# A change to a kernel

A Trainium2 kernel in raw Bass. Each change is traced through the code before it is run; then its result is given, and at the end why.

## The inputs

From the reference program:

~~~python
kernel_name = 'mk_early_fusion_d1_tok_img1024_r4_e7c503'
~~~

The reference program's inputs, by name, type and shape:

~~~text
x: float32 [32, 3, 224, 224]
txt: float32 [32, 128, 256]
L0_tok_W: float32 [256, 588]
L0_tok_b: float32 [256]
L0_attn_scale1: float32 [256]
L0_attn_scale2: float32 [256]
L0_attn_gamma: float32 [256]
L0_attn_qkv_w: float32 [768, 256]
L0_attn_proj_w: float32 [256, 256]
L0_attn_proj_b: float32 [256]
L0_attn_conv1_w: float32 [512, 256]
L0_attn_conv1_b: float32 [512]
L0_attn_conv2_w: float32 [256, 512]
L0_attn_conv2_b: float32 [256]
L0_ffn_W_fc: float32 [1024, 256]
L0_ffn_ln_w: float32 [1024]
L0_ffn_ln_b: float32 [1024]
L0_ffn_W_proj: float32 [256, 1024]
~~~

## The kernel

This version passes the check below. Parts that the changes do not touch are left out, as marked.

~~~python
import numpy as np
from contextlib import ExitStack
import concourse.bass as bass
from concourse import mybir
P = 128
BATCHES = 32
GRID, PATCH, CHANNELS = 16, 14, 3
PATCHES = GRID * GRID
PIXELS = CHANNELS * PATCH * PATCH
TEXT = 128
TOKENS = PATCHES + TEXT
TILES = TOKENS // P
IMAGE_TILES = PATCHES // P
DIM = 256
GROUPS = DIM // P
HEADS, HEAD = 16, 16
GROUP_HEADS = P // HEAD
HIDDEN = 512
HIDDEN_TILES = HIDDEN // P
WIDE = 1024
WIDE_TILES = WIDE // P
PAIRS = WIDE_TILES // 2
FULL = PIXELS // P
REST = PIXELS - FULL * P
LN_EPS = 1e-5
RMS_EPS = 1e-6
WEIGHT_SCALE = 64.0
KV_SCALE = 1.0 / 64
Q_SCALE = 16384.0
OUT_SCALE = 8.0
GELU_SCALE = 16.0
ATTN_SCALE = OUT_SCALE * WEIGHT_SCALE
MLP_SCALE = GELU_SCALE * WEIGHT_SCALE
RMS_FACTOR = (DIM ** 0.5 + RMS_EPS) / DIM ** 0.5
DEN_EPS = 1e-6 * Q_SCALE * KV_SCALE
FIRST_LOOPED, LAST_LOOPED = 4, 29
def build(nc, image, text, tok_w, tok_b, columns, rows, qkv_w, proj_w, conv1_w, conv2_w, fc_w,
          ffn_w, out):
    fp32, fp16, bf16 = mybir.dt.float32, mybir.dt.float16, mybir.dt.bfloat16
    ALU, ACT, AX = mybir.AluOpType, mybir.ActivationFunctionType, mybir.AxisListType
    out_v = out.rearrange("b (t p) e -> b p t e", p=P)
    ctx = ExitStack()
    with ctx:
        def sb(name, shape, dt=fp32):
            return ctx.enter_context(nc.sbuf_tensor(name, shape, dt))
        def sem(name):
            return ctx.enter_context(nc.semaphore(name))
        tok_hi, tok_lo = (sb(f"tok_{s}", [P, FULL + 1, DIM], fp16) for s in ("hi", "lo"))
        qkv_hi, qkv_lo = (sb(f"qkv_{s}", [P, GROUPS, 3 * DIM], fp16) for s in ("hi", "lo"))
        proj_hi, proj_lo = (sb(f"proj_{s}", [P, GROUPS, DIM], fp16) for s in ("hi", "lo"))
        conv1_hi, conv1_lo = (sb(f"conv1_{s}", [P, GROUPS, HIDDEN], fp16) for s in ("hi", "lo"))
        conv2_hi, conv2_lo = (sb(f"conv2_{s}", [P, HIDDEN_TILES, DIM], fp16) for s in ("hi", "lo"))
# ... lines 53 to 69 left out
        rows_all = sb("rows_all", [P, 3 * DIM])
        gamma_all, proj_b_all, conv2_b_all = (rows_all[:, n * DIM:(n + 1) * DIM] for n in range(3))
        tok_raw = sb("tok_raw", [P, FULL + 1, DIM])
        qkv_raw = sb("qkv_raw", [P, GROUPS, 3 * DIM])
        proj_raw = sb("proj_raw", [P, GROUPS, DIM])
        bias_rest = sb("bias_rest", [P, DIM])
        bias_part = sb("bias_part", [P, DIM], bf16)
        absolute_sum = sb("absolute_sum", [P, 2])
        ones_f = sb("ones_f", [P, P])
        threshold = sb("threshold", [P, 2, 3])
        pixels = [sb(f"pixels{p}", [P, FULL + 1, PATCHES]) for p in range(2)]
        pixels_hi, pixels_lo = (sb(f"pixels_{s}", [P, FULL + 1, PATCHES], fp16) for s in ("hi", "lo"))
        h = [sb(f"h{p}", [P, TILES, DIM]) for p in range(2)]
# ... lines 83 to 89 left out
        aT_hi, aT_lo = (sb(f"aT_{s}", [P, GROUPS, TOKENS], fp16) for s in ("hi", "lo"))
# ... lines 91 to 95 left out
        q_hi, q_lo = (sb(f"q_{s}", [P, GROUPS, TOKENS], fp16) for s in ("hi", "lo"))
        kv = sb("kv", [P, GROUPS, P + GROUP_HEADS])
        kv_hi, kv_lo = (sb(f"kv_{s}", [P, GROUPS, P + GROUP_HEADS], fp16) for s in ("hi", "lo"))
# ... lines 99 to 101 left out
        readT_hi, readT_lo = (sb(f"readT_{s}", [P, GROUPS, TOKENS], fp16) for s in ("hi", "lo"))
        x1 = sb("x1", [P, TILES, DIM])
        unread1 = sb("unread1", [P, TILES, DIM], bf16)
        squares1 = sb("squares1", [P, TILES])
        rms = sb("rms", [P, TILES])
# ... lines 107 to 109 left out
        xT_hi, xT_lo = (sb(f"xT_{s}", [P, GROUPS, TOKENS], fp16) for s in ("hi", "lo"))
        hid = sb("hid", [P, HIDDEN_TILES, TOKENS])
        hid_hi, hid_lo = (sb(f"hid_{s}", [P, HIDDEN_TILES, TOKENS], fp16) for s in ("hi", "lo"))
        h2 = sb("h2", [P, TILES, DIM])
        h2s = [sb(f"h2s{p}", [P, TILES, DIM]) for p in range(2)]
        stats2 = sb("stats2", [P, TILES, 6])
        mv2 = sb("mv2", [P, TILES, 2])
        var2 = sb("var2", [P, TILES])
        rstd2 = sb("rstd2", [P, TILES])
        hn = sb("hn", [P, TILES, DIM])
        hT_hi, hT_lo = (sb(f"hT_{s}", [P, GROUPS, TOKENS], fp16) for s in ("hi", "lo"))
        g = sb("g", [P, WIDE_TILES, TOKENS])
        g_square = sb("g_square", [P, WIDE_TILES, TOKENS])
        g_part, square_part = (sb(f"{s}_part", [P, 2, TOKENS]) for s in ("g", "square"))
        g_total, square_total = (sb(f"{s}_total", [P, TOKENS]) for s in ("g", "square"))
        g_mean = sb("g_mean", [P, TILES])
        g_minus_mean = sb("g_minus_mean", [P, TILES])
        g_square_mean = sb("g_square_mean", [P, TILES])
        g_mean_square = sb("g_mean_square", [P, TILES])
        g_var = sb("g_var", [P, TILES])
        g_rstd = sb("g_rstd", [P, TILES])
        gw_hi, gw_lo = (sb(f"gw_{s}", [P, WIDE_TILES, TOKENS], fp16) for s in ("hi", "lo"))
# ... lines 132 to 135 left out
        RAW = GROUPS * WIDE
# ... lines 137 to 140 left out
        unread_abs = [x[:, 0:RAW] for x in (gw_hi_flat, gw_lo_flat)]
        below = gw_hi_flat[:, 0:RAW]
        hid_flat = hid[:, :, :].rearrange("p n f -> p (n f)")
        ln_b_wide, ln_w_wide = (x[:, 0:WIDE].rearrange("p (n f) -> p n f", n=WIDE_TILES) for x in (hid_flat, fc_raw))
        BANK = 512
        A, B, C, D = (ctx.enter_context(nc.psum_tensor(f"pair_{s}", [P, 2 * BANK], fp32)) for s in "ABCD")
        def by_token(pair):
            return pair[:, 0:TILES * DIM].rearrange("p (t e) -> p t e", t=TILES)
        def by_channel(pair):
            return pair[:, :].rearrange("p (g n) -> p g n", g=2)[:, :, 0:TOKENS]
# ... lines 151 to 157 left out
        ND = P + GROUP_HEADS
# ... lines 159 to 164 left out
        sums_ps = C[:, BANK + DIM:BANK + DIM + 2 * TILES]
# ... lines 166 to 185 left out
        pe_sums = sem("pe_sums")
# ... lines 187 to 190 left out
        act_g, act_g_square = ([sem(f"act_{s}{j}") for j in range(PAIRS)] for s in ("g", "g_square"))
# ... lines 192 to 206 left out
        pool_g_part, pool_square_part = ([None] + [sem(f"pool_{s}_part{j}") for j in range(1, PAIRS)]
                                         for s in ("g", "square"))
        pool_g_total, pool_square_total = (sem(f"pool_{s}_total") for s in ("g", "square"))
        def reached(engine, semaphore, count):
            if not isinstance(count, int) or count > 0:
                engine.wait_ge(semaphore, count)
        class Step:
            def __init__(self, pair, parity):
                self.looped = not isinstance(pair, int)
                step = 2 * pair + parity
                self.parity = parity
                self.embed, self.attn, self.mlp, self.ffn, self.fetch = (
                    step + d if self.looped or 0 <= step + d < BATCHES else None
                    for d in (1, 0, -1, -2, 2))
                if self.looped:
                    self.pair = pair
                else:
                    self.pair = step // 2
        def run(engine, body, ahead=None):
            for step in range(-1, FIRST_LOOPED):
                if ahead and step in ahead:
                    ahead[step]()
                body(Step(step // 2, step % 2))
            with engine.Fori(FIRST_LOOPED // 2, (LAST_LOOPED + 1) // 2) as pair:
                for parity in range(2):
                    body(Step(pair, parity))
            for step in range(LAST_LOOPED + 1, BATCHES + 2):
                body(Step(step // 2, step % 2))
        block = ctx.enter_context(nc.Block())
        @block.sync
        def _(sp):
            def fetch_pixels(parity, b):
                sp.dma_start(pixels[parity][:, 0:FULL, :],
                             image[b, 0:FULL * P, :].rearrange("(n p) f -> p n f", p=P)
                             ).then_inc(pixels_loaded[parity], 16)
                sp.dma_start(pixels[parity][0:REST, FULL, :],
                             image[b, FULL * P:PIXELS, :]).then_inc(pixels_loaded[parity], 16)
            sp.dma_start(tok_raw[:, 0:FULL, :], tok_w[0:FULL * P, :].rearrange("(n p) f -> p n f", p=P)
                         ).then_inc(tok_loaded, 16)
            sp.wait_ge(ones_row_set, 1)
            sp.dma_start(tok_raw[0:REST, FULL, :], tok_w[FULL * P:PIXELS, :]).then_inc(tok_loaded, 16)
            sp.dma_start(tok_raw[REST:REST + 1, FULL, :], tok_b[None, :]).then_inc(tok_loaded, 16)
            fetch_pixels(0, 0)
            fetch_pixels(1, 1)
            sp.dma_start(fc_raw.rearrange("p (n f) -> p n f", n=GROUPS),
                         fc_w.rearrange("(n p) f -> p n f", p=P)).then_inc(fc_loaded, 16)
            sp.dma_start(ffn_raw.rearrange("p (n f) -> p n f", n=WIDE_TILES),
                         ffn_w.rearrange("(n p) f -> p n f", p=P)).then_inc(ffn_loaded, 16)
            def body(s):
                if s.embed is not None:
                    p = 1 - s.parity
                    reached(sp, dve_hx, s.embed - 1)
                    sp.dma_start(h[p][:, IMAGE_TILES, :], text[s.embed, :, :]).then_inc(text_loaded[p], 16)
                if s.fetch is not None and not (isinstance(s.fetch, int) and s.fetch < 2):
                    reached(sp, act_pixels, s.fetch - 1)
                    reached(sp, dve_pixels, s.fetch - 1)
                    fetch_pixels(s.parity, s.fetch)
                if s.ffn is not None:
                    for t in range(TILES):
                        reached(sp, dve_result[t], s.ffn + 1)
                    sp.dma_start(out_v[s.ffn, :, :, :], result[s.parity][:, :, :]).then_inc(stored[s.parity], 16)
            run(sp, body)
            for p in range(2):
                sp.wait_ge(stored[p], 16 * (BATCHES // 2))
        @block.gpsimd
        def _(pool):
            G = nc.gpsimd
# ... lines 274 to 277 left out
            G.memset(attn_scale[:, :], ATTN_SCALE)
            G.memset(ones_f[:, :], 1.0)
            G.memset(ones_bf[:, :], 1.0)
            G.memset(attn_bias[:, :], 0.0)
            G.memset(v[:, :, :, P:P + 1], 1.0).then_inc(pool_chain, 1)
            pool.wait_ge(pool_chain, 1)
            G.affine_select(out=identity[:, :], in_=identity[:, :], compare_op=ALU.not_equal, fill=1.0,
# ... lines 285 to 291 left out
            G.tensor_copy(block_mask[:, :, :], head_mask[:, :, None].to_broadcast([P, GROUP_HEADS, HEAD])
                          ).then_inc(setup_done, 1)
            def power(dst, src, n, done):
                return G.tensor_tensor(dst, src, minus_half[:, 0:n], ALU.pow).then_inc(done, 1)
            def body(s):
                def add_pair(src, part, done, ready, j):
                    b = s.ffn
                    reached(pool, ready[j], b + 1)
                    if j == 1:
                        reached(pool, ready[0], b + 1)
                        first = src[:, 0:2, :]
                    else:
                        reached(pool, done[j - 1], b + 1)
                        first = part[:, :, :]
                    G.tensor_tensor(part[:, :, :], first, src[:, 2 * j:2 * j + 2, :], ALU.add).then_inc(done[j], 1)
                def add_halves(part, total, parts_done, done):
                    b = s.ffn
                    reached(pool, parts_done[PAIRS - 1], b + 1)
                    reached(pool, pe_sums, b)
                    G.tensor_tensor(total[:, :], part[:, 0, :], part[:, 1, :], ALU.add).then_inc(done, 1)
                def add_g(j):
                    if j == 1:
                        reached(pool, pool_g_total, s.ffn)
                    add_pair(g, g_part, pool_g_part, act_g, j)
                def add_square(j):
                    if j == 1:
                        reached(pool, pool_square_total, s.ffn)
                    add_pair(g_square, square_part, pool_square_part, act_g_square, j)
# ... lines 320 to 322 left out
                if s.mlp is not None:
                    b = s.mlp
                    reached(pool, dve_mv2, b + 1)
                    G.tensor_tensor(var2[:, :], mv2[:, :, 1], eps[:, 0:TILES], ALU.add).then_inc(pool_var2, 1)
                    reached(pool, pool_var2, b + 1)
                    reached(pool, dve_hn, b)
# ... lines 329 to 336 left out
                    reached(pool, dve_mv1, b + 1)
                    reached(pool, dve_a, b)
                    power(rstd1[:, 0:TILES], mv1[:, :, 1], TILES, pool_rstd1)
                if s.ffn is not None:
                    add_square(3)
                    add_halves(square_part, square_total, pool_square_part, pool_square_total)
                if s.embed is not None:
                    b, p = s.embed, 1 - s.parity
                    G.tensor_tensor(var1[:, :], mv1[:, :, 1], eps[:, 0:TILES], ALU.add).then_inc(pool_var1, 1)
                    reached(pool, pool_var1, b + 1)
                    power(rstd1[:, TILES:2 * TILES], var1[:, :], TILES, pool_rstd1_eps)
# ... lines 348 to 356 left out
                    G.tensor_tensor(ratio[p][:, :], ratio_part[:, TILES:2 * TILES], attn_scale[:, 0:TILES],
                                    ALU.mult).then_inc(pool_ratio, 1)
                if s.ffn is not None:
                    b = s.ffn
                    reached(pool, dve_g_means, b + 1)
                    G.tensor_tensor(g_mean_square[:, :], g_mean[:, :], g_mean[:, :], ALU.mult).then_inc(pool_g_mean_square, 1)
                    reached(pool, pool_g_mean_square, b + 1)
                    G.tensor_tensor(g_var[:, :], g_square_mean[:, :], g_mean_square[:, :],
                                    ALU.subtract).then_inc(pool_g_var, 1)
                    reached(pool, pool_g_var, b + 1)
                    for t in range(TILES):
                        reached(pool, dve_result[t], b)
                    power(g_rstd[:, :], g_var[:, :], TILES, pool_g_rstd)
                if s.attn is not None:
                    b = s.attn
                    reached(pool, act_squares1, b + 1)
                    reached(pool, dve_xn, b)
                    power(rms[:, :], squares1[:, :], TILES, pool_rms)
                if s.mlp is not None:
                    b = s.mlp
                    reached(pool, dve_h2, b + 1)
# ... lines 378 to 387 left out
            def shift_known():
                pool.wait_ge(shift_ready, 1)
            run(pool, body, {1: shift_known})
        @block.vector
        def _(dve):
            V = nc.vector
            links = [0]
            def link(ins):
                links[0] += 1
                ins.then_inc(setup_chain, 1)
                dve.wait_ge(setup_chain, links[0])
            def split(hi, lo, src):
                link(V.tensor_copy(hi, src))
                link(V.tensor_tensor(lo, src, hi, ALU.subtract))
# ... lines 402 to 404 left out
            def embedding_weights():
                dve.wait_ge(tok_loaded, 16 * 3)
                link(V.tensor_scalar(tok_raw[:, :, :], tok_raw[:, :, :], WEIGHT_SCALE, None, ALU.mult))
                split(tok_hi[:, :, :], tok_lo[:, :, :], tok_raw[:, :, :])
                V.memset(spacer[:, :], 0.0).then_inc(tok_ready, 1)
                dve.wait_ge(columns_loaded, 16)
                dve.wait_ge(qkv_loaded, 16)
                for i in range(GROUPS):
                    last = V.tensor_scalar(qkv_raw[:, i, :], qkv_raw[:, i, :], scale1_cols[:, i:i + 1],
# ... lines 414 to 464 left out
                dve.wait_ge(pe_shift, 1)
                V.tensor_copy(ln_weight_sum[:, :], D[:, DIM:2 * DIM])
                V.tensor_copy(ln_shift[:, :], D[:, 0:DIM]).then_inc(shift_ready, 1)
            def body(s):
                def low(dst, ps, hi, b, ready, war, war_count, done):
                    reached(dve, ready, b + 1)
                    reached(dve, war, war_count)
                    V.tensor_tensor(dst, ps, hi, ALU.subtract).then_inc(done, 1)
                def split_g(j):
                    b = s.ffn
                    reached(dve, act_g[j], b + 1)
                    reached(dve, pe_ffn[TILES - 1], b)
                    for n in (2 * j, 2 * j + 1):
                        last = V.tensor_scalar(gw_hi[:, n, :], g[:, n, :], ln_w_cols[:, n:n + 1], None, ALU.mult)
                    last.then_inc(dve_gw_hi[j], 1)
                    reached(dve, dve_gw_hi[j], b + 1)
                    for n in (2 * j, 2 * j + 1):
                        last = V.scalar_tensor_tensor(gw_lo[:, n, :], g[:, n, :], ln_w_cols[:, n:n + 1], gw_hi[:, n, :],
                                                      ALU.mult, ALU.subtract)
                    last.then_inc(dve_gw[j], 1)
                def means():
                    b = s.ffn
                    reached(dve, pe_sums, b + 1)
                    reached(dve, pool_g_var, b)
                    V.tensor_scalar(g_mean[:, :], sums_ps[:, 0:TILES], 1.0 / WIDE, None, ALU.mult)
                    V.tensor_scalar(g_minus_mean[:, :], sums_ps[:, 0:TILES], -1.0 / WIDE, None, ALU.mult)
                    V.tensor_scalar(g_square_mean[:, :], sums_ps[:, TILES:2 * TILES], 1.0 / WIDE, LN_EPS,
                                    ALU.mult, ALU.add).then_inc(dve_g_means, 1)
                    reached(dve, dve_g_means, b + 1)
                def centre(t):
                    b = s.ffn
                    reached(dve, pe_ffn[t], b + 1)
                    reached(dve, dve_result[t], b)
                    V.scalar_tensor_tensor(centred[:, t, :], ln_weight_sum[:, :], g_minus_mean[:, t:t + 1],
                                           ffn_ps[t], ALU.mult, ALU.add).then_inc(dve_centred[t], 1)
                def finish(t):
                    b, p = s.ffn, s.parity
                    reached(dve, dve_centred[t], b + 1)
                    reached(dve, pool_g_rstd, b + 1)
                    if t == 0:
                        reached(dve, pool_h2s, b + 1)
                        if s.looped:
                            dve.wait_ge(stored[p], 16 * (s.pair - 1))
                        elif s.pair > 1:
                            dve.wait_ge(stored[p], 16 * (s.pair - 1))
                    V.scalar_tensor_tensor(result[p][:, t, :], centred[:, t, :], g_rstd[:, t:t + 1], h2s[p][:, t, :],
                                           ALU.mult, ALU.add).then_inc(dve_result[t], 1)
                if s.embed is not None:
                    b, p = s.embed, 1 - s.parity
                    reached(dve, act_pixels, b + 1)
                    reached(dve, pe_tok, b)
                    V.tensor_tensor(pixels_lo[:, :, :], pixels[p][:, :, :], pixels_hi[:, :, :],
                                    ALU.subtract).then_inc(dve_pixels, 1)
                if s.attn is not None:
                    b = s.attn
                    reached(dve, act_k01, b + 1)
# ... lines 521 to 550 left out
                if s.attn is not None:
# ... lines 552 to 563 left out
                    reached(dve, dve_kv_hi, b + 1)
                    V.tensor_tensor(kv_lo[:, :, :], kv[:, :, :], kv_hi[:, :, :], ALU.subtract).then_inc(dve_kv, 1)
                if s.ffn is not None:
                    split_g(0)
# ... lines 568 to 581 left out
                    for t in range(TILES):
                        last = V.bn_aggr(mv2[:, t, :], stats2[:, t, :])
                    last.then_inc(dve_mv2, 1)
                if s.ffn is not None:
                    split_g(2)
                if s.attn is not None:
                    b = s.attn
                    reached(dve, pe_read, b + 1)
# ... lines 590 to 598 left out
                            read_ps[:, n, :, 0:P].rearrange("p t (a c) -> p t a c", c=HEAD),
                            z[:, n, :, :][:, :, :, None].to_broadcast([P, TILES, GROUP_HEADS, HEAD]), ALU.mult)
                    last.then_inc(dve_read, 1)
                if s.mlp is not None:
                    b = s.mlp
                    reached(dve, pool_rstd2, b + 1)
                    reached(dve, pe_hT, b)
                    for t in range(TILES):
                        last = V.tensor_scalar(hn[:, t, :], h2[:, t, :], mv2[:, t, 0:1], rstd2[:, t:t + 1],
                                               ALU.subtract, ALU.mult)
                    last.then_inc(dve_hn, 1)
                if s.ffn is not None:
                    split_g(3)
                if s.embed is not None:
                    b, p = s.embed, 1 - s.parity
                    reached(dve, act_h, b + 1)
                    dve.wait_ge(text_loaded[p], 16 * (s.pair + 1 if s.parity == 0 else s.pair + 2))
                    for t in range(TILES):
                        last = V.bn_stats(stats1[:, t, :], h[p][:, t, :])
# ... lines 618 to 631 left out
                        last = V.tensor_scalar(a[p][:, t, :], h[p][:, t, :], mv1[:, t, 0:1], rstd1[:, t:t + 1],
                                               ALU.subtract, ALU.mult)
                    last.then_inc(dve_a, 1)
                if s.attn is not None:
                    b, p = s.attn, s.parity
                    reached(dve, pe_attn, b + 1)
                    reached(dve, pool_ratio, b + 1)
                    reached(dve, act_squares1, b)
                    for t in range(TILES):
                        last = V.scalar_tensor_tensor(x1[:, t, :], a[p][:, t, :], ratio[p][:, t:t + 1],
                                                      attn_ps[:, t, :], ALU.mult, ALU.add)
                    last.then_inc(dve_x1, 1)
                if s.ffn is not None:
                    means()
                    centre(0)
                if s.embed is not None:
                    low(aT_lo[:, :, :], aT_ps, aT_hi[:, :, :], s.embed, act_aT, pe_q, s.embed, dve_aT)
                if s.attn is not None:
                    b, p = s.attn, s.parity
                    reached(dve, dve_x1, b + 1)
                    reached(dve, pool_hxb, b)
                    V.scalar_tensor_tensor(hx[:, :, :], x1[:, :, :], 1.0 / ATTN_SCALE, h[p][:, :, :], ALU.mult,
                                           ALU.add).then_inc(dve_hx, 1)
                if s.ffn is not None:
                    centre(1)
                    centre(2)
                if s.attn is not None:
                    b = s.attn
                    reached(dve, pool_rms, b + 1)
                    reached(dve, pe_xT, b)
                    for t in range(TILES):
                        last = V.tensor_scalar(xn[:, t, :], x1[:, t, :], rms[:, t:t + 1], DIM ** 0.5, ALU.mult, ALU.mult)
                    last.then_inc(dve_xn, 1)
                if s.ffn is not None:
                    for t in range(TILES):
                        finish(t)
            run(dve, body, {-1: embedding_weights, 0: attention_weights, 1: mlp_weights})
        @block.scalar
        def _(act):
            S = nc.scalar
            act.dma_start(cols_all[:, :], columns).then_inc(columns_loaded, 16)
            act.dma_start(qkv_raw[:, :, :], qkv_w.rearrange("(n p) f -> p n f", p=P)).then_inc(qkv_loaded, 16)
            act.dma_start(rows_all[:, :], rows.to_broadcast([P, 3 * DIM])).then_inc(rows_loaded, 16)
            act.dma_start(proj_raw[:, :, :], proj_w.rearrange("(n p) f -> p n f", p=P)).then_inc(proj_loaded, 16)
            act.dma_start(conv1_raw, conv1_w.rearrange("(n p) f -> p n f", p=P)).then_inc(conv1_loaded, 16)
            act.dma_start(conv2_raw, conv2_w.rearrange("(n p) f -> p n f", p=P)).then_inc(conv2_loaded, 16)
            def absolute_sums():
                act.wait_ge(fc_loaded, 16)
                act.wait_ge(ffn_loaded, 16)
                for n, raw in enumerate((fc_raw, ffn_raw)):
                    last = S.activation(unread_abs[n], raw, ACT.Abs, accum_out=absolute_sum[:, n:n + 1])
                last.then_inc(absolute_summed, 1)
                act.wait_ge(columns_loaded, 16)
            def body(s):
                def high(dst, ps, b, ready, war, war_count, done):
                    reached(act, ready, b + 1)
                    reached(act, war, war_count)
                    S.activation(dst, ps, ACT.Copy).then_inc(done, 1)
                def gelu(j):
                    b = s.ffn
                    reached(act, pe_g[j], b + 1)
                    reached(act, dve_gw[j], b)
                    reached(act, act_g_square[j], b)
                    reached(act, pool_g_part[max(j, 1)], b)
                    S.activation(g[:, 2 * j:2 * j + 2, :], g_ps[j], ACT.Gelu).then_inc(act_g[j], 1)
                def square(j):
                    b = s.ffn
                    reached(act, act_g[j], b + 1)
                    reached(act, pool_square_part[max(j, 1)], b)
                    S.activation(g_square[:, 2 * j:2 * j + 2, :], g[:, 2 * j:2 * j + 2, :],
                                 ACT.Square).then_inc(act_g_square[j], 1)
                if s.embed is not None:
                    b, p = s.embed, 1 - s.parity
                    act.wait_ge(pixels_loaded[p], 32 * (s.pair + 1 if s.parity == 0 else s.pair + 2))
                    reached(act, pe_tok, b)
                    S.activation(pixels_hi[:, :, :], pixels[p][:, :, :], ACT.Copy).then_inc(act_pixels, 1)
                if s.attn is not None:
                    b = s.attn
                    reached(act, pe_kv01, b + 1)
                    reached(act, act_k, b)
                    S.activation(k_square[:, 0:2, :], kv01_ps[:, :, 0:DIM], ACT.Square,
                                 scale=1.0 / WEIGHT_SCALE).then_inc(act_k01, 1)
                    reached(act, pe_kv2, b + 1)
                    S.activation(k_square[:, 2, :], kv2_ps[:, 0:DIM], ACT.Square,
                                 scale=1.0 / WEIGHT_SCALE).then_inc(act_k2, 1)
                if s.mlp is not None:
                    high(xT_hi[:, :, :], xT_ps, s.mlp, pe_xT, pe_hid23, s.mlp, act_xT)
# ... lines 719 to 755 left out
                                 ).then_inc(act_h, 1)
                if s.attn is not None:
                    high(readT_hi[:, :, :], readT_ps, s.attn, pe_readT, pe_attn, s.attn, act_readT)
                if s.embed is not None:
                    high(aT_hi[:, :, :], aT_ps, s.embed, pe_aT, pe_q, s.embed, act_aT)
                if s.attn is not None:
                    b = s.attn
                    reached(act, dve_x1, b + 1)
                    reached(act, pool_rms, b)
                    for t in range(TILES):
                        last = S.activation(unread1[:, t, :], x1[:, t, :], ACT.Square, accum_out=squares1[:, t:t + 1])
                    last.then_inc(act_squares1, 1)
            run(act, body, {0: absolute_sums})
        @block.tensor
        def _(pe):
            T = nc.tensor
            def ahead_of_embedding():
                pe.wait_ge(tok_ready, 1)
            def ahead_of_attention():
                pe.wait_ge(setup_done, 1)
                pe.wait_ge(absolute_summed, 1)
                T.matmul(D[:, 0:2], ones_f[:, :], absolute_sum[:, :], start=True, stop=True).then_inc(pe_absolute, 1)
                pe.wait_ge(qkv_ready, 1)
            def ahead_of_mlp():
                pe.wait_ge(ternary_ready, 1)
                pe.wait_ge(dve_readT, 1)
                for n in range(WIDE_TILES):
                    last = T.matmul(D[:, 0:DIM], ln_b_wide[:, n, :], ffn_q32[:, n, :], start=n == 0,
                                    stop=n == WIDE_TILES - 1)
                for n in range(WIDE_TILES):
                    last = T.matmul(D[:, DIM:2 * DIM], ln_w_wide[:, n, :], ffn_q32[:, n, :], start=n == 0,
                                    stop=n == WIDE_TILES - 1)
                last.then_inc(pe_shift, 1)
            def three(dst, pairs, bias=None):
                products = []
                for (s_hi, s_lo), (m_hi, m_lo) in pairs:
                    products += [(s_hi, m_hi), (s_hi, m_lo), (s_lo, m_hi)]
                if bias is not None:
                    products.append((ones_bf[:, :], bias))
                for n, (stationary, mov) in enumerate(products):
                    last = T.matmul(dst, stationary, mov, start=n == 0, stop=n == len(products) - 1)
                return last
            def tile(x, c, t):
                return x[:, c, t * P:(t + 1) * P]
            def turn(ps, src):
                for c in range(GROUPS):
                    for t in range(TILES):
                        last = T.transpose(ps[:, c, t * P:(t + 1) * P], src[:, t, c * P:(c + 1) * P], identity[:, :])
                return last
            def body(s):
                def keys_values(t, ps):
                    return three(ps, [((tile(aT_hi, c, t), tile(aT_lo, c, t)),
                                             (qkv_hi[:, c, DIM:], qkv_lo[:, c, DIM:])) for c in range(GROUPS)])
                def wide(j):
                    for half in range(2):
                        w = slice((2 * j + half) * P, (2 * j + half + 1) * P)
                        n = 0
                        for c in range(GROUPS):
                            for part in (hT_hi, hT_lo):
                                last = T.matmul(g_ps[j][:, half, :], fc_q[:, c, w], part[:, c, :], start=n == 0, stop=n == 3)
                                n += 1
                    last.then_inc(pe_g[j], 1)
                def narrow(t):
                    n = 0
                    for w in range(WIDE_TILES):
                        if t == 0 and w % 2 == 0:
                            reached(pe, dve_gw[w // 2], s.ffn + 1)
                        for part in (gw_hi, gw_lo):
                            last = T.matmul(ffn_ps[t], tile(part, w, t), ffn_q[:, w, :], start=n == 0,
                                            stop=n == 2 * WIDE_TILES - 1)
                            n += 1
                    last.then_inc(pe_ffn[t], 1)
                def sums():
                    reached(pe, pool_g_total, s.ffn + 1)
                    reached(pe, pool_square_total, s.ffn + 1)
                    for n, total in enumerate((g_total, square_total)):
                        for t in range(TILES):
                            at = n * TILES + t
                            last = T.matmul(sums_ps[:, at:at + 1], total[:, t * P:(t + 1) * P], ones_f[:, 0:1],
                                            start=True, stop=True)
                    last.then_inc(pe_sums, 1)
                if s.attn is not None:
                    b = s.attn
# ... lines 839 to 968 left out
                                     [((tile(readT_hi, c, t), tile(readT_lo, c, t)), (proj_hi[:, c, :], proj_lo[:, c, :]))
                                      for c in range(GROUPS)], bias=attn_bias[:, :])
                    last.then_inc(pe_attn, 1)
                if s.ffn is not None:
                    sums()
                if s.embed is not None:
                    b, p = s.embed, 1 - s.parity
                    reached(pe, dve_a, b + 1)
# ... lines 977 to 982 left out
                    if s.attn is not None:
                        reached(pe, dve_readT, s.attn + 1)
                    narrow(2)
            run(pe, body, {-1: ahead_of_embedding, 0: ahead_of_attention, 1: ahead_of_mlp})
_INS = ["image", "text", "tok_w", "tok_b", "columns", "rows", "qkv_w", "proj_w", "conv1_w", "conv2_w",
        "fc_w", "ffn_w"]
def kernel(x, txt, L0_tok_W, L0_tok_b, L0_attn_scale1, L0_attn_scale2, L0_attn_gamma, L0_attn_qkv_w,
# ... lines 990 to 1004 left out
    for name, array in zip(_INS, given):
        array = np.ascontiguousarray(array)
        arrays[f"in_{name}"] = array
        args.append(nc.dram_tensor(f"in_{name}", array.shape, mybir.dt.from_np(array.dtype),
                                   kind="ExternalInput").ap())
    out = nc.dram_tensor("out", (BATCHES, TOKENS, DIM), mybir.dt.float32, kind="ExternalOutput").ap()
# ... lines 1011 to 1014 left out
~~~

## The check

Each version is built for the chip and then run in the instruction-level simulator with its race detector on. The run must end, and the outputs must be finite and agree with the reference within bounds. A version can fail by a data race, a semaphore race, a deadlock, NaN or inf, wrong values, a read of memory that it has not written, or a refusal by the build. The simulator fills memory that was never written with NaN and refuses most reads of bytes that still belong to an earlier tile. The race detector takes semaphore waits and drains, with what follows from them, as order. Queue order serves between TensorE's matmuls and transposes, except in the row-tile case below; on another engine it does not order a compute instruction's write after an earlier compute instruction's read, whatever the distance. It also counts as data races, when nothing orders them, two engines on one PSUM bank and 32-partition quadrant, reads included; two matmuls from different row tiles of one tiling mode into one bank and quadrant; and two Pool instructions in which different Q7 cores both read or both write the same 16 partitions, the cores being counted from each operand's start partition. A wait on an engine's compute instruction covers its earlier compute instructions. Most reads of SBUF or PSUM bytes last written under another tensor's name are refused, padding included.

## Change 1, to the kernel above

~~~diff
--- before.py
+++ after.py
@@ -31,6 +31,7 @@
 GELU_SCALE = 16.0
 ATTN_SCALE = OUT_SCALE * WEIGHT_SCALE
 MLP_SCALE = GELU_SCALE * WEIGHT_SCALE
+SQUARE_SCALE = 1.0 / 16
 RMS_FACTOR = (DIM ** 0.5 + RMS_EPS) / DIM ** 0.5
 DEN_EPS = 1e-6 * Q_SCALE * KV_SCALE
 FIRST_LOOPED, LAST_LOOPED = 4, 29
@@ -70,12 +71,12 @@
         rows_all = sb("rows_all", [P, 3 * DIM])
         gamma_all, proj_b_all, conv2_b_all = (rows_all[:, n * DIM:(n + 1) * DIM] for n in range(3))
         tok_raw = sb("tok_raw", [P, FULL + 1, DIM])
-        qkv_raw = sb("qkv_raw", [P, GROUPS, 3 * DIM])
         proj_raw = sb("proj_raw", [P, GROUPS, DIM])
         bias_rest = sb("bias_rest", [P, DIM])
         bias_part = sb("bias_part", [P, DIM], bf16)
         absolute_sum = sb("absolute_sum", [P, 2])
         ones_f = sb("ones_f", [P, P])
+        ones_16 = sb("ones_16", [P, 2], fp16)
         threshold = sb("threshold", [P, 2, 3])
         pixels = [sb(f"pixels{p}", [P, FULL + 1, PATCHES]) for p in range(2)]
         pixels_hi, pixels_lo = (sb(f"pixels_{s}", [P, FULL + 1, PATCHES], fp16) for s in ("hi", "lo"))
@@ -122,6 +123,7 @@
         g_square = sb("g_square", [P, WIDE_TILES, TOKENS])
         g_part, square_part = (sb(f"{s}_part", [P, 2, TOKENS]) for s in ("g", "square"))
         g_total, square_total = (sb(f"{s}_total", [P, TOKENS]) for s in ("g", "square"))
+        total_hi, total_lo = (sb(f"total_{s}", [P, 2, TOKENS], fp16) for s in ("hi", "lo"))
         g_mean = sb("g_mean", [P, TILES])
         g_minus_mean = sb("g_minus_mean", [P, TILES])
         g_square_mean = sb("g_square_mean", [P, TILES])
@@ -141,6 +143,7 @@
         unread_abs = [x[:, 0:RAW] for x in (gw_hi_flat, gw_lo_flat)]
         below = gw_hi_flat[:, 0:RAW]
         hid_flat = hid[:, :, :].rearrange("p n f -> p (n f)")
+        qkv_raw = hid_flat.rearrange("p (n f) -> p n f", n=GROUPS)
         ln_b_wide, ln_w_wide = (x[:, 0:WIDE].rearrange("p (n f) -> p n f", n=WIDE_TILES) for x in (hid_flat, fc_raw))
         BANK = 512
         A, B, C, D = (ctx.enter_context(nc.psum_tensor(f"pair_{s}", [P, 2 * BANK], fp32)) for s in "ABCD")
@@ -207,6 +210,7 @@
         pool_g_part, pool_square_part = ([None] + [sem(f"pool_{s}_part{j}") for j in range(1, PAIRS)]
                                          for s in ("g", "square"))
         pool_g_total, pool_square_total = (sem(f"pool_{s}_total") for s in ("g", "square"))
+        act_total_hi, pool_total = ([sem(f"{s}{n}") for n in range(2)] for s in ("act_total_hi", "pool_total"))
         def reached(engine, semaphore, count):
             if not isinstance(count, int) or count > 0:
                 engine.wait_ge(semaphore, count)
@@ -278,6 +282,7 @@
             G.memset(attn_scale[:, :], ATTN_SCALE)
             G.memset(ones_f[:, :], 1.0)
             G.memset(ones_bf[:, :], 1.0)
+            G.memset(ones_16[:, :], 1.0)
             G.memset(attn_bias[:, :], 0.0)
             G.memset(v[:, :, :, P:P + 1], 1.0).then_inc(pool_chain, 1)
             pool.wait_ge(pool_chain, 1)
@@ -307,8 +312,12 @@
                 def add_halves(part, total, parts_done, done):
                     b = s.ffn
                     reached(pool, parts_done[PAIRS - 1], b + 1)
-                    reached(pool, pe_sums, b)
                     G.tensor_tensor(total[:, :], part[:, 0, :], part[:, 1, :], ALU.add).then_inc(done, 1)
+                def low_total(n):
+                    b = s.ffn
+                    reached(pool, act_total_hi[n], b + 1)
+                    G.tensor_tensor(total_lo[:, n, :], (g_total, square_total)[n][:, :], total_hi[:, n, :],
+                                    ALU.subtract).then_inc(pool_total[n], 1)
                 def add_g(j):
                     if j == 1:
                         reached(pool, pool_g_total, s.ffn)
@@ -337,11 +346,6 @@
                     reached(pool, dve_mv1, b + 1)
                     reached(pool, dve_a, b)
                     power(rstd1[:, 0:TILES], mv1[:, :, 1], TILES, pool_rstd1)
-                if s.ffn is not None:
-                    add_square(3)
-                    add_halves(square_part, square_total, pool_square_part, pool_square_total)
-                if s.embed is not None:
-                    b, p = s.embed, 1 - s.parity
                     G.tensor_tensor(var1[:, :], mv1[:, :, 1], eps[:, 0:TILES], ALU.add).then_inc(pool_var1, 1)
                     reached(pool, pool_var1, b + 1)
                     power(rstd1[:, TILES:2 * TILES], var1[:, :], TILES, pool_rstd1_eps)
@@ -357,6 +361,10 @@
                     G.tensor_tensor(ratio[p][:, :], ratio_part[:, TILES:2 * TILES], attn_scale[:, 0:TILES],
                                     ALU.mult).then_inc(pool_ratio, 1)
                 if s.ffn is not None:
+                    low_total(0)
+                    add_square(3)
+                    add_halves(square_part, square_total, pool_square_part, pool_square_total)
+                    low_total(1)
                     b = s.ffn
                     reached(pool, dve_g_means, b + 1)
                     G.tensor_tensor(g_mean_square[:, :], g_mean[:, :], g_mean[:, :], ALU.mult).then_inc(pool_g_mean_square, 1)
@@ -407,6 +415,7 @@
                 link(V.tensor_scalar(tok_raw[:, :, :], tok_raw[:, :, :], WEIGHT_SCALE, None, ALU.mult))
                 split(tok_hi[:, :, :], tok_lo[:, :, :], tok_raw[:, :, :])
                 V.memset(spacer[:, :], 0.0).then_inc(tok_ready, 1)
+                split_pixels(0, 0)
                 dve.wait_ge(columns_loaded, 16)
                 dve.wait_ge(qkv_loaded, 16)
                 for i in range(GROUPS):
@@ -465,6 +474,11 @@
                 dve.wait_ge(pe_shift, 1)
                 V.tensor_copy(ln_weight_sum[:, :], D[:, DIM:2 * DIM])
                 V.tensor_copy(ln_shift[:, :], D[:, 0:DIM]).then_inc(shift_ready, 1)
+            def split_pixels(b, p):
+                reached(dve, act_pixels, b + 1)
+                reached(dve, pe_tok, b)
+                V.tensor_tensor(pixels_lo[:, :, :], pixels[p][:, :, :], pixels_hi[:, :, :],
+                                ALU.subtract).then_inc(dve_pixels, 1)
             def body(s):
                 def low(dst, ps, hi, b, ready, war, war_count, done):
                     reached(dve, ready, b + 1)
@@ -488,7 +502,7 @@
                     reached(dve, pool_g_var, b)
                     V.tensor_scalar(g_mean[:, :], sums_ps[:, 0:TILES], 1.0 / WIDE, None, ALU.mult)
                     V.tensor_scalar(g_minus_mean[:, :], sums_ps[:, 0:TILES], -1.0 / WIDE, None, ALU.mult)
-                    V.tensor_scalar(g_square_mean[:, :], sums_ps[:, TILES:2 * TILES], 1.0 / WIDE, LN_EPS,
+                    V.tensor_scalar(g_square_mean[:, :], sums_ps[:, TILES:2 * TILES], 1.0 / (WIDE * SQUARE_SCALE ** 2), LN_EPS,
                                     ALU.mult, ALU.add).then_inc(dve_g_means, 1)
                     reached(dve, dve_g_means, b + 1)
                 def centre(t):
@@ -509,12 +523,6 @@
                             dve.wait_ge(stored[p], 16 * (s.pair - 1))
                     V.scalar_tensor_tensor(result[p][:, t, :], centred[:, t, :], g_rstd[:, t:t + 1], h2s[p][:, t, :],
                                            ALU.mult, ALU.add).then_inc(dve_result[t], 1)
-                if s.embed is not None:
-                    b, p = s.embed, 1 - s.parity
-                    reached(dve, act_pixels, b + 1)
-                    reached(dve, pe_tok, b)
-                    V.tensor_tensor(pixels_lo[:, :, :], pixels[p][:, :, :], pixels_hi[:, :, :],
-                                    ALU.subtract).then_inc(dve_pixels, 1)
                 if s.attn is not None:
                     b = s.attn
                     reached(dve, act_k01, b + 1)
@@ -582,8 +590,6 @@
                     for t in range(TILES):
                         last = V.bn_aggr(mv2[:, t, :], stats2[:, t, :])
                     last.then_inc(dve_mv2, 1)
-                if s.ffn is not None:
-                    split_g(2)
                 if s.attn is not None:
                     b = s.attn
                     reached(dve, pe_read, b + 1)
@@ -599,15 +605,8 @@
                             read_ps[:, n, :, 0:P].rearrange("p t (a c) -> p t a c", c=HEAD),
                             z[:, n, :, :][:, :, :, None].to_broadcast([P, TILES, GROUP_HEADS, HEAD]), ALU.mult)
                     last.then_inc(dve_read, 1)
-                if s.mlp is not None:
-                    b = s.mlp
-                    reached(dve, pool_rstd2, b + 1)
-                    reached(dve, pe_hT, b)
-                    for t in range(TILES):
-                        last = V.tensor_scalar(hn[:, t, :], h2[:, t, :], mv2[:, t, 0:1], rstd2[:, t:t + 1],
-                                               ALU.subtract, ALU.mult)
-                    last.then_inc(dve_hn, 1)
-                if s.ffn is not None:
+                if s.ffn is not None:
+                    split_g(2)
                     split_g(3)
                 if s.embed is not None:
                     b, p = s.embed, 1 - s.parity
@@ -632,6 +631,14 @@
                         last = V.tensor_scalar(a[p][:, t, :], h[p][:, t, :], mv1[:, t, 0:1], rstd1[:, t:t + 1],
                                                ALU.subtract, ALU.mult)
                     last.then_inc(dve_a, 1)
+                if s.mlp is not None:
+                    b = s.mlp
+                    reached(dve, pool_rstd2, b + 1)
+                    reached(dve, pe_hT, b)
+                    for t in range(TILES):
+                        last = V.tensor_scalar(hn[:, t, :], h2[:, t, :], mv2[:, t, 0:1], rstd2[:, t:t + 1],
+                                               ALU.subtract, ALU.mult)
+                    last.then_inc(dve_hn, 1)
                 if s.attn is not None:
                     b, p = s.attn, s.parity
                     reached(dve, pe_attn, b + 1)
@@ -641,9 +648,6 @@
                         last = V.scalar_tensor_tensor(x1[:, t, :], a[p][:, t, :], ratio[p][:, t:t + 1],
                                                       attn_ps[:, t, :], ALU.mult, ALU.add)
                     last.then_inc(dve_x1, 1)
-                if s.ffn is not None:
-                    means()
-                    centre(0)
                 if s.embed is not None:
                     low(aT_lo[:, :, :], aT_ps, aT_hi[:, :, :], s.embed, act_aT, pe_q, s.embed, dve_aT)
                 if s.attn is not None:
@@ -652,9 +656,6 @@
                     reached(dve, pool_hxb, b)
                     V.scalar_tensor_tensor(hx[:, :, :], x1[:, :, :], 1.0 / ATTN_SCALE, h[p][:, :, :], ALU.mult,
                                            ALU.add).then_inc(dve_hx, 1)
-                if s.ffn is not None:
-                    centre(1)
-                    centre(2)
                 if s.attn is not None:
                     b = s.attn
                     reached(dve, pool_rms, b + 1)
@@ -662,6 +663,12 @@
                     for t in range(TILES):
                         last = V.tensor_scalar(xn[:, t, :], x1[:, t, :], rms[:, t:t + 1], DIM ** 0.5, ALU.mult, ALU.mult)
                     last.then_inc(dve_xn, 1)
+                if s.ffn is not None:
+                    means()
+                    for t in range(TILES):
+                        centre(t)
+                if s.fetch is not None:
+                    split_pixels(s.fetch, s.parity)
                 if s.ffn is not None:
                     for t in range(TILES):
                         finish(t)
@@ -694,12 +701,18 @@
                     reached(act, act_g_square[j], b)
                     reached(act, pool_g_part[max(j, 1)], b)
                     S.activation(g[:, 2 * j:2 * j + 2, :], g_ps[j], ACT.Gelu).then_inc(act_g[j], 1)
+                def high_total(n):
+                    b = s.ffn
+                    reached(act, (pool_g_total, pool_square_total)[n], b + 1)
+                    reached(act, pe_sums, b)
+                    S.activation(total_hi[:, n, :], (g_total, square_total)[n][:, :], ACT.Copy
+                                 ).then_inc(act_total_hi[n], 1)
                 def square(j):
                     b = s.ffn
                     reached(act, act_g[j], b + 1)
                     reached(act, pool_square_part[max(j, 1)], b)
                     S.activation(g_square[:, 2 * j:2 * j + 2, :], g[:, 2 * j:2 * j + 2, :],
-                                 ACT.Square).then_inc(act_g_square[j], 1)
+                                 ACT.Square, scale=SQUARE_SCALE).then_inc(act_g_square[j], 1)
                 if s.embed is not None:
                     b, p = s.embed, 1 - s.parity
                     act.wait_ge(pixels_loaded[p], 32 * (s.pair + 1 if s.parity == 0 else s.pair + 2))
@@ -756,6 +769,8 @@
                                  ).then_inc(act_h, 1)
                 if s.attn is not None:
                     high(readT_hi[:, :, :], readT_ps, s.attn, pe_readT, pe_attn, s.attn, act_readT)
+                if s.ffn is not None:
+                    high_total(0)
                 if s.embed is not None:
                     high(aT_hi[:, :, :], aT_ps, s.embed, pe_aT, pe_q, s.embed, act_aT)
                 if s.attn is not None:
@@ -765,6 +780,8 @@
                     for t in range(TILES):
                         last = S.activation(unread1[:, t, :], x1[:, t, :], ACT.Square, accum_out=squares1[:, t:t + 1])
                     last.then_inc(act_squares1, 1)
+                if s.ffn is not None:
+                    high_total(1)
             run(act, body, {0: absolute_sums})
         @block.tensor
         def _(pe):
@@ -826,13 +843,13 @@
                             n += 1
                     last.then_inc(pe_ffn[t], 1)
                 def sums():
-                    reached(pe, pool_g_total, s.ffn + 1)
-                    reached(pe, pool_square_total, s.ffn + 1)
-                    for n, total in enumerate((g_total, square_total)):
+                    for n in range(2):
+                        reached(pe, pool_total[n], s.ffn + 1)
                         for t in range(TILES):
                             at = n * TILES + t
-                            last = T.matmul(sums_ps[:, at:at + 1], total[:, t * P:(t + 1) * P], ones_f[:, 0:1],
-                                            start=True, stop=True)
+                            for part in (total_hi, total_lo):
+                                last = T.matmul(sums_ps[:, at:at + 1], tile(part, n, t), ones_16[:, 0:1],
+                                                start=part is total_hi, stop=part is total_lo)
                     last.then_inc(pe_sums, 1)
                 if s.attn is not None:
                     b = s.attn
@@ -969,8 +986,6 @@
                                      [((tile(readT_hi, c, t), tile(readT_lo, c, t)), (proj_hi[:, c, :], proj_lo[:, c, :]))
                                       for c in range(GROUPS)], bias=attn_bias[:, :])
                     last.then_inc(pe_attn, 1)
-                if s.ffn is not None:
-                    sums()
                 if s.embed is not None:
                     b, p = s.embed, 1 - s.parity
                     reached(pe, dve_a, b + 1)
@@ -983,6 +998,7 @@
                     if s.attn is not None:
                         reached(pe, dve_readT, s.attn + 1)
                     narrow(2)
+                    sums()
             run(pe, body, {-1: ahead_of_embedding, 0: ahead_of_attention, 1: ahead_of_mlp})
 _INS = ["image", "text", "tok_w", "tok_b", "columns", "rows", "qkv_w", "proj_w", "conv1_w", "conv2_w",
         "fc_w", "ffn_w"]
~~~

### Trace

1. Hunks in order.
 - Constant `SQUARE_SCALE` = 1/16.
 - `qkv_raw` loses its own SBUF tensor; `ones_16` (fp16, [P, 2]) is new.
 - `total_hi`, `total_lo` (fp16, [P, 2, 384]) are new.
 - `qkv_raw` becomes a view of `hid`.
 - Semaphores `act_total_hi[0..1]`, `pool_total[0..1]` are new.
 - Pool setup: memset of `ones_16`.
 - Pool body: `add_halves` drops its `pe_sums` wait; `low_total` is added; `add_square(3)` and the square halves move behind `pool_ratio`, with `low_total(0)` before and `low_total(1)` after them.
 - DVE: `split_pixels` is factored out, called once in `embedding_weights` and then with `s.fetch` near the end of each step.
 - DVE: the factor in `g_square_mean`; `split_g(2)` moves later; the `hn` block moves behind `dve_a`; `means` and all `centre(t)` move behind the `xn` block.
 - ACT: `high_total(0)`, `high_total(1)`; Square gets `scale=SQUARE_SCALE`.
 - PE: `sums` uses fp16 pairs and moves behind `narrow(2)`.

2. Does `qkv_raw` fit `hid`? `hid` holds 4*384 = 1536 elements per partition, and `qkv_raw` needs 2*768 = 1536. The underlying name is `hid`, written by the ACT DMA and waited for by `dve.wait_ge(qkv_loaded, 16)`. Another user is `ln_b_wide`, 1024 elements of the same bytes. Its writer is in left-out lines, as are the rest of the `qkv_raw` reads. No fault follows from printed lines. SBUF use shrinks: 6144 bytes go, while 4 + 3072 arrive.

3. Are the scales consistent? Square now gives (g/16)^2, so the total is the true sum of squares / 256. `1.0 / (WIDE * SQUARE_SCALE ** 2)` is 256/1024, which restores the mean. The scaling lowers the chance of overflow in fp16, and hi + lo keeps about 22 bits. The values close.

4. Is `ones_16` written before its PE read? The Pool memset precedes `v`'s memset, which carries `pool_chain`; Pool waits on that and later increments `setup_done`, and PE runs `pe.wait_ge(setup_done, 1)` at step 0. `sums` first runs at step 2. Both matmul operands are fp16 and the output is fp32 PSUM: legal. Each column's pair is start on hi, stop on lo, and the pairs are consecutive, so no group is open while another clears the zero region's bits.

5. Total buffers. ACT reads `g_total` after `pool_g_total`, waits `pe_sums` >= b, writes `total_hi`. `low_total` waits `act_total_hi[n]` >= b+1, which transitively covers PE's earlier read of `total_lo`. The dropped `pe_sums` wait in `add_halves` guarded PE's reads of `total`, which are gone; ACT's read of the old total is covered by Pool's previous `act_total_hi` wait, and Pool's own `low_total` read precedes the next write. Is that last order one the detector takes? PE finished `sums` of batch b-1 only after `pool_total[n]`. Pool's later wait on `dve_g_means` of that batch follows `pe_sums`, so it carries that order. Closed.

6. Pixel split. At step -1 `split_pixels(0, 0)` waits `act_pixels` >= 1; ACT's step -1 body (pair -1, parity 1, p = 0) waits `pixels_loaded[0]` >= 32 and increments. At the end of step -1 fetch = 1, parity = 1: the wait is `act_pixels` >= 2, supplied at ACT's step 0 start. ACT needs there the end of its step -1, `absolute_sums` (DMAs only), `pixels_loaded[1]` >= 32 (DMAs too) and `pe_tok` >= 1. DVE has by then issued all its step -1 work, so no cycle is seen. In general, DVE's end of step s waits for ACT's start of step s+1. Indices match: fetch s+2 has parity s%2, as embed does at step s+1 with p = 1 - parity. The refetch at SP still waits `dve_pixels` >= fetch - 1, satisfied earlier than before. At step 31 `s.fetch` is None. Closed.

7. The moved `means`: does any engine need its result before something that DVE now waits for first? DVE order in a step with attn and ffn is now: `x1`, `aT_lo`, `hx`, then
 `reached(dve, pool_rms, b + 1)` with b = s.attn, `xn`, and only then `means()`, whose third instruction does `.then_inc(dve_g_means, 1)`.
 Pool order is: `pool_ratio`, then under `if s.ffn is not None` `low_total(0)`, `add_square(3)`, `add_halves`, `low_total(1)`, `reached(pool, dve_g_means, b + 1)`, `g_mean_square`, `g_var`, `g_rstd`, and only then, under `if s.attn is not None`, `power(rms[:, :], squares1[:, :], TILES, pool_rms)`.

8. Real numbers. Step 0: attn = 0, ffn = -2 gives None, so Pool has no `dve_g_means` wait; `pool_rms` becomes 1. Step 1: attn = 1, ffn None; `pool_rms` becomes 2. Step 2: attn = 2, ffn = 0. DVE waits `pool_rms` >= 3 before `xn`; the value is 2. Pool waits `dve_g_means` >= 1 before its third rms power; the value is 0. `dve_g_means` is incremented only in `means()`, called once, below DVE's blocked wait. `pool_rms` is incremented only in the power below Pool's blocked wait.

9. Could an unseen line break the cycle? The hunks show the Pool `dve_g_means` wait and the attn block after it as unmoved. A single shared queue per engine keeps each wait ahead of what follows it, so DVE and Pool hold each other for ever. Before the change `means()` stood ahead of `hx` and `xn`, so Pool was released first. The cycle is new and independent of timing.

10. Is another stop possible earlier? `hn` now follows `dve_a`; the PE order of the `hT` transposes against the embedding is left out, so an earlier hang at step 1 cannot be excluded. The `low_total` waits themselves: `act_total_hi[1]` follows `act_squares1`, which needs `dve_x1`, which needs `pool_ratio`, already issued by Pool. That part is fine. `sums` after `narrow(2)` waits `pool_total[1]`, also reachable.

11. `split_g(2)` moved next to `split_g(3)`: its own waits go along, `act_g[2]`, `pe_ffn[TILES - 1]` and `dve_gw_hi[2]`. No race shows there.

12. Weighing: scales, operands, pixel order and the total buffers close. The cycle between DVE's `pool_rms` wait and Pool's `dve_g_means` wait is met at step 2 on every schedule. No race or bad value is established ahead of it. The forecast is a hang.

Verdict before the run: it deadlocks (chance of passing: 2 in 100).

### Result

The version deadlocked.

~~~text
DeadlockException: Deadlock detected!
simulate(): machine quiescent with 8 timeline(s) still parked — deadlock:
  Core 0: DVE waits for PL, PL waits for DVE.
  The program has branches, so an instruction said to be still to come may never run.
  Core 0: DVE is stuck at I-1130 (EventSemaphore, just before kernel.py:664): pool_rms (Sem225) is 2 and must be >= 3. PL I-315 (TensorTensor, kernel.py:300) would add 1, but comes 4 instructions after I-308, where PL is stuck; 5 more instructions would add to it.
  Core 0: PL is stuck at I-308 (TensorTensor, kernel.py:370): dve_g_means (Sem213) is 0 and must be >= 1. DVE I-1137 (TensorScalarPtr, kernel.py:505) would add 1, but comes 6 instructions after I-1130, where DVE is stuck; 7 more instructions would add to it.
  Core 0: SP is stuck at I-82 (EventSemaphore, just before kernel.py:271): dve_result0 (Sem210) is 0 and must be >= 1. DVE I-1151 (TensorScalarPtr, kernel.py:524) would add 1, but comes 14 instructions after I-1130, where DVE is stuck; 7 more instructions would add to it.
  Core 0: PE is stuck at I-3491 (EventSemaphore, just before kernel.py:820): dve_xn (Sem197) is 2 and must be >= 3. DVE I-1133 (TensorScalarPtr, kernel.py:664) would add 1, but comes 3 instructions after I-1130, where DVE is stuck; 5 more instructions would add to it.
  Core 0: ACT is stuck at I-2238 (EventSemaphore, just before kernel.py:696): pe_xT (Sem128) is 2 and must be >= 3. PE I-3497 (Matmult, kernel.py:820) would add 1, but comes 6 instructions after I-3491, where PE is stu
~~~

## Trying a fix

Steps 7 to 9 found it: DVE is parked on `pool_rms` at 2 of 3 before `xn`, Pool on `dve_g_means` at 0 of 1. A repair must release one first; restoring `means()` and the centres ahead of `xn` also keeps their PSUM reads behind `dve_xn`.

~~~diff
--- before.py
+++ after.py
@@ -657,4 +657,8 @@
                     V.scalar_tensor_tensor(hx[:, :, :], x1[:, :, :], 1.0 / ATTN_SCALE, h[p][:, :, :], ALU.mult,
                                            ALU.add).then_inc(dve_hx, 1)
+                if s.ffn is not None:
+                    means()
+                    for t in range(TILES):
+                        centre(t)
                 if s.attn is not None:
                     b = s.attn
@@ -664,8 +668,4 @@
                         last = V.tensor_scalar(xn[:, t, :], x1[:, t, :], rms[:, t:t + 1], DIM ** 0.5, ALU.mult, ALU.mult)
                     last.then_inc(dve_xn, 1)
-                if s.ffn is not None:
-                    means()
-                    for t in range(TILES):
-                        centre(t)
                 if s.fetch is not None:
                     split_pixels(s.fetch, s.parity)
~~~

`means()` needs `pe_sums`, and the message has PE already past step 2's `sums` while `dve_xn` was 2, so `sums` does not need that `xn`. Pool then gets `dve_g_means` and reaches its `rms` power. No semaphore count or space total changes. The main risk is a PSUM reuse in left-out PE lines that relied on `dve_aT` covering the means; a pass is likely. Chance of passing: 77 in 100.

The patched version passed the check.

The run confirms that the patch cures the cycle; no chip ran it. It gives up part of the change: `xn` again follows `means()` and the centres, and with them the `pe_sums` wait. "behind `dve_xn`" misstates it: those reads come before that increment. The PSUM benefit, and PE "already past" `sums`, were guesses at left-out lines. Pool's rms block could instead move ahead of its `dve_g_means` wait, which would also break this cycle.

## Why change 1 failed

The deciding rule, that an engine does not go past an unmet wait to reach a later increment, comes from the code's queue order. The Trainium skill's PSUM page calls the VectorE and GpSimd queues strict FIFO, and its page on debugging hangs lists unsatisfiable semaphore waits as a cause. Before the change, `means()` stood ahead of the `xn` block and released Pool. A chip would hang too (not run).

The trace in hindsight. The trace's forecast was right, and steps 7 and 8 decided it.

Step 10 left open an earlier hang at step 1 from the moved `hn` block, since the PE order is left out; the first run settles that, as it reached step 2, and the patched version passes with that move kept. Step 2 left open the left-out readers of `qkv_raw` and the writer of `ln_b_wide`; the pass settles these for the simulator.

To carry over. When a block that increments a semaphore moves behind another wait on its engine, list what the consumer of that increment issues after its own wait. If the passed-over wait needs one of those, directly or through other engines, and nothing else can supply it, the queues lock.
